# A change to a kernel

A Trainium2 kernel in raw Bass. Each change is traced through the code before it is run; then its result is given, and at the end why.

## The inputs

From the reference program:

~~~python
kernel_name = 'mk_adj_preln_d4_adj_64_060e91'
~~~

The reference program's inputs, by name, type and shape:

~~~text
x: float32 [4096, 64]
adj: float32 [4096, 4096]
L0_gnn_W: float32 [64, 64]
L0_gnn_b: float32 [64]
L0_gnn_scale: float32 []
L0_gnn_Wq: float32 [64, 64]
L0_gnn_bq: float32 [64]
L0_gnn_scale_q: float32 []
L0_gnn_Wk: float32 [64, 64]
L0_gnn_bk: float32 [64]
L0_gnn_scale_k: float32 []
L0_gnn_att_bias: float32 []
L0_gnn_att_scale: float32 []
L1_gnn_weight: float32 [64, 64]
L1_gnn_bias: float32 [64]
L2_gnn_t: float32 [1]
L3_gnn_W: float32 [64, 128]
~~~

## The kernel

This version passes the check below. Parts that the changes do not touch are left out, as marked.

~~~python
from contextlib import ExitStack
import concourse.bass as bass
from concourse import mybir
F32 = mybir.dt.float32
F16 = mybir.dt.float16
BF16 = mybir.dt.bfloat16
F8 = mybir.dt.float8e4
I32 = mybir.dt.int32
I16 = mybir.dt.int16
ALU = mybir.AluOpType
ACT = mybir.ActivationFunctionType
AX = mybir.AxisListType
P = 128
LO = 2.0 ** 11
CUT = 100
BIAS = 127
EPS = 1e-5
TINY = 1e-8
# ... lines 19 to 25 stand in the diff
    CT = CH // P
    C = N // CH
    HALF = T // 2
    assert D == 64 and T == 32 and C == 8
    ctx = ExitStack()
    with ctx:
        def sb(name, shape, dt):
            return ctx.enter_context(nc.sbuf_tensor(name, shape, dt))
        def sem(name):
            return ctx.enter_context(nc.semaphore(name))
        adj8 = sb("adj8", [P, C, T, CH], F8)
        x = sb("x", [P, T, D], F32)
        feat = sb("feat", [P, T, D], F32)
        keys = sb("keys", [P, 2, N], F16)
        queries = sb("queries", [P, N], F16)
        att = sb("att", [P, 3, 2 * CH], F32)
        scratch = sb("scratch", [P, 5632], F32)
        consts = sb("consts", [P, NC_], F32)
        w0 = sb("w0", [D + 1, D], F32)
        wqk = sb("wqk", [D + 1, 2 * D], F32)
# ... lines 46 to 55 stand in the diff
        warm = sb("warm", [P, 1], F32)
        ident16 = sb("ident16", [P, P], F16)
        rank_w = sb("rank_w", [P, P], BF16)
        carry_w = sb("carry_w", [P, P], BF16)
        st = sb("st", [P, 6, HALF], F32)
        stlq = sb("stlq", [P, 6 * 2 * 16], F32)
        stp = sb("stp", [P, 6, CT], F32)
        ident = consts[:, 0:P]
        c2 = consts[:, P:P + D]
        both = consts[:, P + D:P + 2 * D]
        hilo1, hilo3 = consts[:, NC_ - 2:NC_ - 1], consts[:, NC_ - 1:NC_]
# ... lines 67 to 73 stand in the diff
        pairs_a = scratch[:, 0:2048].bitcast(F16).rearrange("p (t w) -> p t w", t=T)
        sums = scratch[:, 2048:4096].rearrange("p (r n) -> p r n", r=4)
        ysb = scratch[:, 4096:5120].rearrange("p (r t d) -> p r t d", r=4, t=CT)
        tmp_p = scratch[:, 5120:5632].rearrange("p (r t d) -> p r t d", r=2, t=CT)
        pairs_b = queries[:, :].rearrange("p (t w) -> p t w", t=T)
        rdeg = keys[:, :, :].rearrange("p a n -> p (a n)").bitcast(F32)
        att_bytes = att[:, :, :].rearrange("p r n -> p (r n)")
        NW = 8
        weights = att_bytes[:, 0:NW * CH // 2].bitcast(BF16).rearrange("p (r n) -> p r n", r=NW)
        weight_bits = att_bytes[:, 0:NW * CH // 2].bitcast(I16).rearrange("p (r n) -> p r n", r=NW)
        squares = att_bytes.rearrange("p (r n) -> p r n", r=3)
        qk_rows = squares[:, 2, :].rearrange("p (t w) -> p t w", t=QT)
        tmp_v = att_bytes[:, 2048:2560].rearrange("p (r t d) -> p r t d", r=2, t=CT)
        h_turned = att_bytes[:, 0:2 * CH].rearrange("p (r n) -> p r n", r=2)
        ps = ctx.enter_context(nc.psum_tensor("ps", [P, 8, CH], F32))
        ps_flat = ps[:, :, :].rearrange("p b n -> p (b n)")
        ps16 = ps_flat.bitcast(F16).rearrange("p (b n) -> p b n", b=8)
        x_loaded = [sem(f"x_loaded{g}") for g in range(2)]
        small_loaded = sem("small_loaded")
# ... lines 93 to 95 left out
        adj_loaded = [[sem(f"adj_loaded{c}_{h}") for h in range(2)] for c in range(C)]
        consts_cast = sem("consts_cast")
        ones_set = sem("ones_set")
        scal_spread = sem("scal_spread")
        scal_copied = sem("scal_copied")
        exps_ready = sem("exps_ready")
        z_params = sem("z_params")
# ... lines 103 to 112 stand in the diff
        h_ready = sem("h_ready")
        h_turned_ps = sem("h_turned_ps")
        h_turned_sb = sem("h_turned_sb")
        lin_ready = sem("lin_ready")
        lin_acted = sem("lin_acted")
# ... lines 118 to 121 left out
        qk_acted = sem("qk_acted")
        qk_pairs = sem("qk_pairs")
        pairs_turned = sem("pairs_turned")
        pairs_stored = sem("pairs_stored")
# ... lines 126 to 129 left out
        y_copied = [sem(f"y_copied{l}") for l in range(4)]
# ... lines 131 to 137 left out
        sum_copied = [sem(f"sum_copied{l}") for l in range(4)]
        count_ready = sem("count_ready")
        deg_read = sem("deg_read")
        deg_ready = sem("deg_ready")
        y_ready = [sem(f"y_ready{l}") for l in range(4)]
        h3_turned_ps = sem("h3_turned_ps")
        h3_turned_sb = sem("h3_turned_sb")
        out_ready = sem("out_ready")
        out_stored = sem("out_stored")
        def chunk_tiles(c):
            return slice(c * CT, (c + 1) * CT)
        L0_CHUNKS = list(range(C))[::-1]
        STEPS = T // 2
        L0 = [(c, (k + STEPS // 2) % STEPS) for c in L0_CHUNKS for k in range(STEPS)]
# ... lines 152 to 157 stand in the diff
            for by, done in ((BY_DVE[layer], node_dve[layer]), (BY_POOL[layer], node_pool[layer])):
                last = max([by.index(c) + 1 for c in chunks if c in by], default=0)
                if last:
                    eng.wait_ge(done, last)
        def chain(eng, counter):
            n = [0]
            def do(ins):
                n[0] += 1
                ins.then_inc(counter, 1)
                eng.wait_ge(counter, n[0])
            return do
        def rsqrt(eng, do, y, v, t, vh):
            do(eng.tensor_scalar(y.bitcast(I32), v.bitcast(I32), -0.5, RSQRT_SEED, ALU.mult, ALU.add))
            do(eng.tensor_scalar(vh, v, -0.5, 1.0, ALU.mult, ALU.mult))
            for _ in range(3):
                do(eng.tensor_tensor(t, y, y, ALU.mult))
                do(eng.tensor_tensor(t, t, vh, ALU.mult))
                if eng is gpsimd:
                    do(eng.tensor_scalar(t, t, 1.0, 1.5, ALU.mult, ALU.add))
# ... lines 177 to 182 stand in the diff
                return
            width = D // 2
            do(eng.tensor_tensor(work[:, :, 0:width], v[:, :, 0:width], v[:, :, width:D], ALU.add))
            while width > 2:
                width //= 2
                do(eng.tensor_tensor(work[:, :, 0:width], work[:, :, 0:width], work[:, :, width:2 * width], ALU.add))
            do(eng.tensor_tensor(total, work[:, :, 0], work[:, :, 1], ALU.add))
        def spread(v, n):
            return v.unsqueeze(2).to_broadcast([P, v.shape[1], n])
        def node_update(eng, do, layer, c, y, s, tmp, pairs, done):
            on_dve = eng is not gpsimd
            tiles = chunk_tiles(c)
            X, H = x[:, tiles, :], feat[:, tiles, :]
            a, b = tmp[:, 0], tmp[:, 1]
            if layer == 0:
# ... lines 198 to 201 left out
                do(eng.tensor_scalar(s[:, 0], s[:, 0], FLT_MAX, 0.0, ALU.min, ALU.max))
                do(eng.tensor_tensor(s[:, 0], s[:, 0], s[:, 1], ALU.add))
# ... lines 204 to 209 left out
            else:
# ... lines 211 to 213 left out
                if on_dve:
                    do(eng.scalar_tensor_tensor(X, H, -0.1, X, ALU.mult, ALU.add))
                    do(eng.tensor_tensor(X, X, spread(s[:, 0], D), ALU.add))
                else:
                    do(eng.tensor_scalar(b, H, -0.1, 1.0, ALU.mult, ALU.mult))
                    do(eng.tensor_tensor(b, b, spread(s[:, 0], D), ALU.add))
                    do(eng.tensor_tensor(X, X, b, ALU.add))
            row_sum(eng, do, s[:, 0], X, a)
            if on_dve:
                do(eng.scalar_tensor_tensor(a, spread(s[:, 0], D), -1.0 / D, X, ALU.mult, ALU.add))
            else:
                do(eng.tensor_scalar(s[:, 0], s[:, 0], -1.0 / D, 1.0, ALU.mult, ALU.mult))
                do(eng.tensor_tensor(a, X, spread(s[:, 0], D), ALU.add))
            do(eng.tensor_tensor(b, a, a, ALU.mult))
            row_sum(eng, do, s[:, 1], b, b)
            do(eng.tensor_scalar(s[:, 1], s[:, 1], 1.0 / D, EPS, ALU.mult, ALU.add))
            rsqrt(eng, do, s[:, 2], s[:, 1], s[:, 3], s[:, 4])
            h = H if layer > 0 else b
            if on_dve:
                do(eng.scalar_tensor_tensor(h, a, 0.0, spread(s[:, 2], D), ALU.max, ALU.mult))
            else:
                do(eng.tensor_scalar(a, a, FLT_MAX, 0.0, ALU.min, ALU.max))
                do(eng.tensor_tensor(h, a, spread(s[:, 2], D), ALU.mult))
# ... lines 237 to 242 stand in the diff
        block = ctx.enter_context(nc.Block())
        @block.sync
        def _(sp):
# ... lines 246 to 252 stand in the diff
            for c in range(C):
                sp.wait_ge(out_ready, c + 1)
                sp.dma_start(outr[:, chunk_tiles(c), :], x[:, chunk_tiles(c), :]).then_inc(out_stored, 16)
            sp.wait_ge(out_stored, 16 * C)
        @block.gpsimd
        def _(pool):
            for c in L0_CHUNKS:
                for h in (1, 0):
                    dst = adj8[:, c, h * HALF:(h + 1) * HALF, :].rearrange("p b n -> p (b n)")
                    src = adj_in[:, c, h * HALF * CH:(h + 1) * HALF * CH]
# ... lines 263 to 291 stand in the diff
                    n = L0_CHUNKS.index(c) if layer == 0 else c
                    pool.wait_ge(y_copied[layer], n + 1)
                    node_update(pool, do, layer, c, ysb[:, n % 4], stp, tmp_p, pairs, node_pool[layer])
        @block.scalar
        def _(act):
# ... lines 297 to 314 stand in the diff
                act.activation(turned[0:D, u // 2, (u % 2) * QT * P:(u % 2 + 1) * QT * P],
                               ps_flat[0:D, (u % 2) * QT * P:(u % 2 + 1) * QT * P], ACT.Copy).then_inc(sb_sem, 1)
            def lorentz_inputs(view, sq, times, ready, n, acted):
                act.wait_ge(ready, n + 1)
                act.activation(times, view[..., 0], ACT.Sigmoid).then_inc(acted, 1)
# ... lines 320 to 330 stand in the diff
                               stq[:, 0, u % 2, :].rearrange("p (t s) -> p t s", s=2),
# ... lines 332 to 341 stand in the diff
            for u in range(2, 4):
                turned_to_sb(u, h_turned_ps, h_turned_sb)
            feat_inputs(1)
            for u in range(2):
                turned_to_sb(u, f_turned_ps, f_turned_sb)
# ... lines 347 to 361 stand in the diff
                    act.wait_ge(z_ready, n + 1)
                    z = ps[:, 2 * (n % 3):2 * (n % 3) + 2, :]
                    act.activation(z, z, ACT.Sigmoid, scale=zscale[:, :], bias=zbias[:, :]).then_inc(sig_ready, 1)
                if n >= STEPS and n % STEPS == 2 or n == len(L0) + 2:
                    i = (n - 3) // STEPS
                    act.wait_ge(att_used, (i + 1) * STEPS)
                    act.activation(sums[:, i % 4, :], ps[:, 6 + i % 2, :], ACT.Copy).then_inc(sum_copied[0], 1)
                if n >= STEPS and n % STEPS == 4 or n == len(L0) + 4:
# ... lines 370 to 373 left out
                    act.activation(ysb[:, i % 4], ps[:, 6 + i % 2, 0:CT * D].rearrange("p (t d) -> p t d", d=D),
                                   ACT.Copy).then_inc(y_copied[0], 1)
            for r in range(2):
                for n in range(r * len(L1) // 2, (r + 1) * len(L1) // 2):
                    if n % 2 == 0:
# ... lines 379 to 381 left out
                        act.activation(weight_bits[:, n % NW, :], ps[:, L1[n][2] % ROUND, :], ACT.Relu)\
                           .then_inc(weight_act, 1)
                for q in range(ROUND):
                    c = r * ROUND + q
                    act.wait_ge(weight_used, (r + 1) * len(L1) // 2 - ROUND + q + 1)
                    act.activation(sums[:, q, :], ps[:, 4 + q, :], ACT.Copy).then_inc(sum_copied[1], 1)
                for q in range(ROUND):
# ... lines 389 to 394 left out
                    act.activation(ysb[:, c % 4], ps[:, q, 0:CT * D].rearrange("p (t d) -> p t d", d=D), ACT.Copy).then_inc(y_copied[1], 1)
            for c in range(C):
                act.wait_ge(sum_ready[2], c + 1)
                act.activation(sums[:, c % 4, :], ps[:, c % OPEN, :], ACT.Copy).then_inc(sum_copied[2], 1)
# ... lines 399 to 403 left out
                act.activation(ysb[:, c % 4], ps[:, 6 + c % 2, 0:CT * D].rearrange("p (t d) -> p t d", d=D),
                               ACT.Copy).then_inc(y_copied[2], 1)
            for c in range(C):
                act.wait_ge(h3_turned_ps, c + 1)
                if c >= 2:
                    act.wait_ge(y_ready[3], c - 1)
                act.activation(h_turned[0:D, c % 2, :], ps[0:D, 6, :], ACT.Copy).then_inc(h3_turned_sb, 1)
        @block.tensor
# ... lines 412 to 418 stand in the diff
                if n:
                    pe.wait_ge(free_sem, n)
                for t in range(QT):
                    at = u % 2 * QT + t
                    last = pe.transpose(ps_flat[0:D, at * P:(at + 1) * P], feat[:, (1 - u // 2) * GT + at, :], ident)
                last.then_inc(ps_sem, 1)
            def linear(u):
                pe.wait_ge(h_turned_sb, u + 1)
                for t in range(QT):
                    at = u % 2 * QT + t
                    last = pe.matmul(ps[:, 4 + u, t * D:(t + 1) * D], turned[0:D + 1, u // 2, at * P:(at + 1) * P],
                                     w0[:, :], start=t == 0, stop=True, skip_group_check=True)
                last.then_inc(lin_ready, 1)
            def linear_qk(u):
                pe.wait_ge(f_turned_sb, u + 1)
# ... lines 434 to 440 stand in the diff
                                     turned[0:D + 1, u // 2, (u % 2 * QT + t) * P:(u % 2 * QT + t + 1) * P],
                                     wqk[:, :], start=t % 4 == 0, stop=True, skip_group_check=True)
                last.then_inc(qk_ready, 1)
            def turn_pairs(u):
                pe.wait_ge(qk_pairs, u + 1)
                if u == 0:
                    pe.wait_ge(f_turned_sb, 4)
                for m, at in enumerate((D, 0, 3 * D)):
# ... lines 449 to 460 stand in the diff
            turn(2, h_ready, h_turned_ps, h_turned_sb, 1)
            turn(3, h_ready, h_turned_ps, h_turned_sb, 2)
            linear(2)
            linear(3)
            turn(0, feat_ready, f_turned_ps, h_turned_sb, 3)
            turn(1, feat_ready, f_turned_ps, h_turned_sb, 4)
            linear_qk(0)
# ... lines 468 to 487 stand in the diff
                last.then_inc(y_ready[layer], 1)
            LAG = 2
            for n in range(len(L0) + LAG + 4):
                if n < len(L0):
                    c, k = L0[n]
                    if n == 0:
                        pe.wait_ge(pairs_stored, 3 * T // QT)
                    if n >= 3:
                        pe.wait_ge(att_ready, n - 2)
                    for h in range(2):
                        z = ps[:, 2 * (n % 3) + h, :]
                        j = slice((2 * k + h) * P, (2 * k + h + 1) * P)
                        q = queries[:, c * CH:(c + 1) * CH]
                        pe.matmul(z, keys[:, 0, j], q, start=True, stop=False)
                        last = pe.matmul(z, keys[:, 1, j], q, start=False, stop=True)
                    last.then_inc(z_ready, 1)
                if LAG <= n < len(L0) + LAG:
# ... lines 505 to 507 left out
                    if first and i >= 2:
                        pe.wait_ge(y_copied[0], i - 1)
                    pe.wait_ge(att_ready, m + 1)
                    for h in range(2):
                        last = pe.matmul(ps[h * D:(h + 1) * D, 6 + i % 2, :], feat[:, 2 * k + h, :],
                                         att[:, m % 3, h * CH:(h + 1) * CH], start=first,
                                         stop=m % STEPS == STEPS - 1)
                    last.then_inc(att_used, 1)
# ... lines 516 to 520 left out
            for r in range(2):
                for s in range(HALF1 + LAG):
                    if s < HALF1:
# ... lines 524 to 528 left out
                        if r == 1 and s < ROUND:
                            pe.wait_ge(y_copied[1], s + 1)
                        pe.matmul(ps[:, q, :], rank_w[:, :], adj8[:, c, b, :], start=b == T - 1, stop=True,
                                  skip_group_check=True).then_inc(rank_ready, 1)
                    if s >= LAG:
# ... lines 534 to 540 left out
                        last = pe.matmul(ps[:, q, :], carry_w[:, :], adj8[:, c, b, :], start=False, stop=True,
                                         skip_group_check=True)
                        if b == 0:
                            last.then_inc(count_ready, 1)
                        if r == 0 and b % CT == CT - 1:
                            wait_updated(pe, 0, [b // CT])
                        if r == 0 and b == T - 1:
                            pe.wait_ge(y_copied[0], C)
                        if r == 1 and b == T - 1:
                            pe.wait_ge(sum_copied[1], ROUND)
                        last = pe.matmul(ps[:, 4 + q, :], pairs_a[:, b, :], weights[:, n % NW, :], start=b == T - 1,
                                         stop=b == 0)
                        last.then_inc(weight_used, 1)
                for q in range(ROUND):
                    if q == 0:
                        pe.wait_ge(deg_read, r * ROUND + ROUND)
                    combine(1, r * ROUND + q, q, q)
            def aggregate(layer, pairs, c, blocks, first, final):
                for b in blocks:
                    last = pe.matmul(ps[:, c % OPEN, :], pairs[:, b, :], adj8[:, c, b, :],
                                     start=first and b == blocks[0], stop=final and b == blocks[-1])
                if final:
                    last.then_inc(sum_ready[layer], 1)
# ... lines 564 to 570 stand in the diff
                        if a == 0 and layer == 2:
                            pe.wait_ge(y_copied[1], C)
                        if a == 0 and layer == 3:
                            pe.wait_ge(sum_copied[2], c + 1 + (OPEN if c < C - OPEN else 0))
                        aggregate(layer, pairs, c, chunk_blocks(a, b), a == 0, False)
# ... lines 576 to 643 stand in the diff
                sq = squares[:, u % 2, :].rearrange("p (t s d) -> p t s d", s=2, d=D)
                dve.wait_ge(qk_acted, 2 * u + 2)
                dve.tensor_reduce(stq[:, 1, u % 2, :].rearrange("p (t s) -> p t s", s=2), sq[:, :, :, 1:D],
                                  AX.X, ALU.add).then_inc(qk_summed, 1)
            def queries_keys(u):
                lin = ps_flat[:, (4 + 2 * (u % 2)) * CH:(6 + 2 * (u % 2)) * CH]\
# ... lines 650 to 678 stand in the diff
                    dve.wait_ge(adj_loaded[c][1 if 2 * k >= HALF else 0], 16)
                if n >= 3:
                    dve.wait_ge(att_used, n - 2)
                dve.tensor_tensor(att[:, n % 3, :].rearrange("p (h i) -> p h i", h=2),
                                  ps[:, 2 * (n % 3):2 * (n % 3) + 2, :],
                                  adj8[:, c, 2 * k:2 * k + 2, :], ALU.mult).then_inc(att_ready, 1)
            for r in range(2):
                for n in range(r * len(L1) // 2, (r + 1) * len(L1) // 2):
                    if n % 2 == 1:
                        dve.wait_ge(rank_ready, n + 1)
                        if n >= NW:
# ... lines 690 to 711 stand in the diff
                    if c >= 4:
# ... lines 713 to 718 stand in the diff
                    X = x[:, chunk_tiles(m), :]
                    dve.scalar_tensor_tensor(X, ps[:, 7, 0:CT * D].rearrange("p (t d) -> p t d", d=D), 0.0, X,
                                             ALU.max, ALU.add).then_inc(out_ready, 1)
def kernel(**inputs):
    import numpy as np
    import concourse.bacc as bacc
    from concourse.bass_utils import run_bass_kernel_spmd
    a = {k: np.asarray(v) for k, v in inputs.items()}
    N, D = a["x"].shape
    T, C = N // 128, 8
    consts = np.zeros((128, NC_), np.float32)
    consts[:, 0:128] = np.eye(128)
    consts[:, 128:192] = np.concatenate([np.eye(D), np.eye(D) * 2.0 ** -11])
    j = np.arange(128)
    rank = 128.0 * (100.0 * np.eye(128) - (j[:, None] > j[None, :]))
    consts[:, 192:256] = np.concatenate([np.eye(D)] * 2)
    consts[:, 256] = np.where(j < D, 2.0 ** 27, 2.0 ** 16)
    consts[:, 257] = np.where(j < D, 1.0, 2.0 ** -11)
    W3 = a["L3_gnn_W"]
    arrays = {
        "x_in": np.ascontiguousarray(a["x"]),
        "adj_in": np.ascontiguousarray(
            a["adj"].T.reshape(T, 128, C, N // C).transpose(1, 2, 0, 3)).reshape(128, C, T * (N // C)),
        "w0_in": np.concatenate([a["L0_gnn_W"].T, a["L0_gnn_b"][None]]),
# ... lines 743 to 752 stand in the diff
        "rank_in": np.concatenate([rank, -128.0 - rank], axis=1).astype(np.float32),
    }
# ... lines 755 to 758 left out
    gnn_program(nc, *args, out)
    r = run_bass_kernel_spmd(nc, [arrays], core_ids=[0])
    return r.results[0]["out"]
~~~

## The check

Each version is built for the chip and then run in the instruction-level simulator with its race detector on. The run must end, and the outputs must be finite and agree with the reference within bounds. A version can fail by a data race, a semaphore race, a deadlock, NaN or inf, wrong values, a read of memory that it has not written, or a refusal by the build. The simulator fills memory that was never written with NaN and refuses most reads of bytes that still belong to an earlier tile.

## Change 1, to the kernel above

~~~diff
--- before.py
+++ after.py
@@ -19,7 +19,7 @@
 FLT_MAX = 3.4028235e38
 RSQRT_SEED = float(0x5F3759DF)
 NC_ = P + 2 * 64 + 2
-def gnn_program(nc, x_in, adj_in, w0_in, wqk_in, scalars_in, w1_in, bias1_in, w3h_in, w3n_in, consts_in, rank_in, out):
+def gnn_program(nc, x_in, adj_in, w0_in, wqk_in, scalars_in, w1_in, w3h_in, w3n_in, consts_in, rank_in, out):
     N, D = x_in.shape
     T = N // P
     CH = 512
@@ -46,10 +46,9 @@
         c1 = sb("c1", [P, D], F32)
         c3 = sb("c3", [P, D], F32)
         w3h = sb("w3h", [D, D], F32)
-        bias1 = sb("bias1", [1, D], F32)
-        scal_row = sb("scal_row", [1, 5], F32)
+        scal_row = sb("scal_row", [1, 5 + D], F32)
         ones_row = sb("ones_row", [1, P], F32)
-        scal = sb("scal", [P, 5], F32)
+        scal = sb("scal", [P, 5 + D], F32)
         exps = sb("exps", [P, 3], F32)
         zscale = sb("zscale", [P, 1], F32)
         zbias = sb("zbias", [P, 1], F32)
@@ -67,7 +66,8 @@
         GT = HALF
         QT = 8
         turned = scratch[:, 0:4096].rearrange("p (r n) -> p r n", r=2)
-        pair_rows = scratch[:, 4096:5376].bitcast(F16).rearrange("p (t w) -> p t w", t=QT)
+        pair_rows = [scratch[:, at:at + 5 * D // 2 * QT].bitcast(F16).rearrange("p (t w) -> p t w", t=QT)
+                     for at in (4096, 0)]
         rank_f32 = scratch[:, 4096:4352]
         stl = scratch[:, 5376:5568].rearrange("p (k t) -> p k t", k=6)
         stq = stlq[:, :].rearrange("p (k r t) -> p k r t", k=6, r=2)
@@ -103,10 +103,10 @@
         dve_step = sem("dve_step")
         pool_step = sem("pool_step")
         ln_squares = sem("ln_squares")
-        lin_summed = sem("lin_summed")
         lin_factor = sem("lin_factor")
         qk_summed = sem("qk_summed")
-        qk_factor = sem("qk_factor")
+        qk_factor_dve = sem("qk_factor_dve")
+        qk_factor_pool = sem("qk_factor_pool")
         qk_rows_ready = sem("qk_rows_ready")
         high_ready = sem("high_ready")
         ln_centred = sem("ln_centred")
@@ -152,6 +152,7 @@
         ROUND = C // 2
         L1 = [(r, b, r * ROUND + q) for r in range(2) for b in range(T)[::-1] for q in range(ROUND)]
         OPEN = 6
+        QK_POOL = [1, 3]
         BY_DVE = {0: [], 1: [4, 5, 6], 2: [0, 1, 3, 4, 6, 7]}
         BY_POOL = {0: L0_CHUNKS, 1: [0, 1, 2, 3, 7], 2: [2, 5]}
         def wait_updated(eng, layer, chunks):
@@ -177,6 +178,22 @@
                     do(eng.tensor_tensor(y, y, t, ALU.mult))
                 else:
                     do(eng.scalar_tensor_tensor(y, t, 1.5, y, ALU.add, ALU.mult))
+        def lorentz_factor(eng, do, S, scale_times, done):
+            scale_times(eng, do, S)
+            do(eng.tensor_tensor(S[2], S[0], S[0], ALU.mult))
+            do(eng.tensor_scalar(S[2], S[2], 1.0, -1.0, ALU.mult, ALU.add))
+            do(eng.tensor_scalar(S[1], S[1], FLT_MAX, TINY, ALU.min, ALU.max))
+            do(eng.tensor_tensor(S[1], S[1], S[2], ALU.mult))
+            rsqrt(eng, do, S[3], S[1], S[4], S[5])
+            eng.tensor_tensor(S[3], S[3], S[2], ALU.mult).then_inc(done, 1)
+        def feature_times(eng, do, S):
+            do(eng.tensor_scalar(S[0], S[0], exps[:, 0:1], 1.1, ALU.mult, ALU.add))
+        def qk_times(eng, do, S):
+            times = S[0].rearrange("p (t s) -> p t s", s=2)
+            do(eng.tensor_tensor(times, times, exps[:, 1:3].unsqueeze(1).to_broadcast([P, QT, 2]), ALU.mult))
+            do(eng.tensor_scalar(S[0], S[0], 1.0, 1.1, ALU.mult, ALU.add))
+        def qk_stats(u):
+            return [stq[:, k, u % 2, :] for k in range(6)]
         def row_sum(eng, do, total, v, work):
             if eng is not gpsimd:
                 do(eng.tensor_reduce(total, v, AX.X, ALU.add))
@@ -237,6 +254,8 @@
             hi, lo = pairs[:, tiles, 0:D], pairs[:, tiles, D:2 * D]
             do(eng.tensor_scalar(hi, h, 1.0, 1.0, ALU.mult, ALU.mult))
             do(eng.tensor_tensor(a, h, hi, ALU.subtract))
+            if layer == 0:
+                do(eng.tensor_tensor(X, X, scal[:, 5:5 + D].unsqueeze(1).to_broadcast([P, CT, D]), ALU.add))
             eng.tensor_scalar(lo, a, LO, 1.0, ALU.mult, ALU.mult).then_inc(done, 1)
             eng.wait_ge(done, (BY_DVE if on_dve else BY_POOL)[layer].index(c) + 1)
         gpsimd = nc.gpsimd
@@ -246,7 +265,7 @@
             xr = x_in.rearrange("(t p) d -> p t d", p=P)
             for g in (1, 0):
                 sp.dma_start(x[:, g * GT:(g + 1) * GT, :], xr[:, g * GT:(g + 1) * GT, :]).then_inc(x_loaded[g], 16)
-            for dst, src in ((w0, w0_in), (wqk, wqk_in), (rank_f32, rank_in), (c1, w1_in), (bias1, bias1_in),
+            for dst, src in ((w0, w0_in), (wqk, wqk_in), (rank_f32, rank_in), (c1, w1_in),
                              (w3h, w3h_in), (c3, w3n_in)):
                 sp.dma_start(dst[:, :], src).then_inc(small_loaded, 16)
             outr = out.rearrange("(t p) d -> p t d", p=P)
@@ -263,29 +282,10 @@
                     pool.dma_start(dst, src, max_dma_last_dim=2048).then_inc(adj_loaded[c][h], 16)
             assert pool is gpsimd
             do = chain(pool, pool_step)
-            def lorentz_factor(S, scale_times):
-                scale_times()
-                do(pool.tensor_tensor(S[2], S[0], S[0], ALU.mult))
-                do(pool.tensor_scalar(S[2], S[2], 1.0, -1.0, ALU.mult, ALU.add))
-                do(pool.tensor_scalar(S[1], S[1], FLT_MAX, TINY, ALU.min, ALU.max))
-                do(pool.tensor_tensor(S[1], S[1], S[2], ALU.mult))
-                rsqrt(pool, do, S[3], S[1], S[4], S[5])
             pool.wait_ge(exps_ready, 1)
-            for g in range(2):
-                S = [stl[:, k, g * GT:(g + 1) * GT] for k in range(6)]
-                pool.wait_ge(lin_summed, g + 1)
-                lorentz_factor(S, lambda: do(pool.tensor_scalar(S[0], S[0], exps[:, 0:1], 1.1, ALU.mult, ALU.add)))
-                pool.tensor_tensor(S[3], S[3], S[2], ALU.mult).then_inc(lin_factor, 1)
-            for u in range(4):
-                S = [stq[:, k, u % 2, :] for k in range(6)]
-                def scale_times():
-                    both_times = S[0].rearrange("p (t s) -> p t s", s=2)
-                    do(pool.tensor_tensor(both_times, both_times,
-                                          exps[:, 1:3].unsqueeze(1).to_broadcast([P, QT, 2]), ALU.mult))
-                    do(pool.tensor_scalar(S[0], S[0], 1.0, 1.1, ALU.mult, ALU.add))
+            for u in QK_POOL:
                 pool.wait_ge(qk_summed, u + 1)
-                lorentz_factor(S, scale_times)
-                pool.tensor_tensor(S[3], S[3], S[2], ALU.mult).then_inc(qk_factor, 1)
+                lorentz_factor(pool, do, qk_stats(u), qk_times, qk_factor_pool)
             pool.wait_ge(pairs_stored, 3 * T // QT)
             for layer, pairs in ((0, pairs_a), (1, pairs_b), (2, pairs_a)):
                 for c in BY_POOL[layer]:
@@ -297,18 +297,16 @@
             act.dma_start(scal_row[:, :], scalars_in).then_inc(scal_loaded, 16)
             act.dma_start(consts[:, :], consts_in).then_inc(consts_loaded, 16)
             act.wait_ge(scal_spread, 1)
-            act.activation(scal[:, :], ps[:, 7, 0:5], ACT.Copy).then_inc(scal_copied, 1)
+            act.activation(scal[:, :], ps[:, 7, 0:5 + D], ACT.Copy).then_inc(scal_copied, 1)
             act.wait_ge(scal_copied, 1)
             act.activation(exps[:, :], scal[:, 0:3], ACT.Exp).then_inc(exps_ready, 1)
             act.wait_ge(exps_ready, 1)
             act.activation(warm[:, :], scal[:, 0:1], ACT.Sigmoid).then_inc(warmed, 1)
             for g in range(2):
                 act.wait_ge(ln_centred, g + 1)
-                if g:
-                    act.wait_ge(h_ready, 1)
                 for q in range(2):
                     tiles = slice((1 - g) * GT + q * QT, (1 - g) * GT + (q + 1) * QT)
-                    act.activation(squares[:, 0, q * QT * D:(q + 1) * QT * D].rearrange("p (t d) -> p t d", d=D),
+                    act.activation(squares[:, g, q * QT * D:(q + 1) * QT * D].rearrange("p (t d) -> p t d", d=D),
                                    feat[:, tiles, :], ACT.Square).then_inc(ln_squares, 1)
             def turned_to_sb(u, ps_sem, sb_sem):
                 act.wait_ge(ps_sem, u + 1)
@@ -320,11 +318,11 @@
                 act.activation(sq, view, ACT.Square).then_inc(acted, 1)
             def feat_inputs(g):
                 lin = ps_flat[:, (4 + 2 * g) * CH:(6 + 2 * g) * CH].rearrange("p (t d) -> p t d", d=D)
-                lorentz_inputs(lin, squares[:, 1 + g, :].rearrange("p (t d) -> p t d", d=D),
+                lorentz_inputs(lin, squares[:, (2 + g) % 3, :].rearrange("p (t d) -> p t d", d=D),
                                stl[:, 0, g * GT:(g + 1) * GT], lin_ready, 2 * g + 1, lin_acted)
             def qk_inputs(u):
                 if u >= 2:
-                    act.wait_ge(qk_pairs, u - 1)
+                    act.wait_ge(qk_rows_ready, u - 1)
                 lin = ps_flat[:, (4 + 2 * (u % 2)) * CH:(6 + 2 * (u % 2)) * CH]
                 lorentz_inputs(lin.rearrange("p (t s d) -> p t s d", s=2, d=D),
                                squares[:, u % 2, :].rearrange("p (t s d) -> p t s d", s=2, d=D),
@@ -332,10 +330,17 @@
                                qk_ready, u, qk_acted)
             def high_halves(u):
                 act.wait_ge(qk_rows_ready, u + 1)
-                if u:
-                    act.wait_ge(pairs_turned, 3 * u)
-                act.activation(pair_rows[:, :, D:2 * D], qk_rows[:, :, D:2 * D], ACT.Copy).then_inc(high_ready, 1)
-                act.activation(pair_rows[:, :, 3 * D:4 * D], qk_rows[:, :, 0:D], ACT.Copy).then_inc(high_ready, 1)
+                if u >= 2:
+                    act.wait_ge(pairs_turned, 3 * (u - 1))
+                rows = pair_rows[u % 2]
+                act.activation(rows[:, :, D:2 * D], qk_rows[:, :, D:2 * D], ACT.Copy).then_inc(high_ready, 1)
+                act.activation(rows[:, :, 3 * D:4 * D], qk_rows[:, :, 0:D], ACT.Copy).then_inc(high_ready, 1)
+            def store_pairs(u):
+                tiles = (1 - u // 2) * GT + u % 2 * QT
+                cols = slice(tiles * P, (tiles + QT) * P)
+                for m, dst in enumerate((keys[:, 0, cols], keys[:, 1, cols], queries[:, cols])):
+                    act.wait_ge(pairs_turned, 3 * u + m + 1)
+                    act.activation(dst, ps16[:, m, :], ACT.Copy).then_inc(pairs_stored, 1)
             for u in range(2):
                 turned_to_sb(u, h_turned_ps, h_turned_sb)
             feat_inputs(0)
@@ -347,15 +352,16 @@
             qk_inputs(0)
             for u in range(2, 4):
                 turned_to_sb(u, f_turned_ps, f_turned_sb)
-            for u in range(4):
-                if u + 1 < 4:
-                    qk_inputs(u + 1)
+            qk_inputs(1)
+            high_halves(0)
+            qk_inputs(2)
+            high_halves(1)
+            store_pairs(0)
+            qk_inputs(3)
+            store_pairs(1)
+            for u in (2, 3):
                 high_halves(u)
-                tiles = (1 - u // 2) * GT + u % 2 * QT
-                cols = slice(tiles * P, (tiles + QT) * P)
-                for m, dst in enumerate((keys[:, 0, cols], keys[:, 1, cols], queries[:, cols])):
-                    act.wait_ge(pairs_turned, 3 * u + m + 1)
-                    act.activation(dst, ps16[:, m, :], ACT.Copy).then_inc(pairs_stored, 1)
+                store_pairs(u)
             act.wait_ge(z_params, 1)
             for n in range(len(L0) + 5):
                 if n < len(L0):
@@ -412,7 +418,7 @@
         def _(pe):
             pe.wait_ge(scal_loaded, 16)
             pe.wait_ge(ones_set, 1)
-            pe.matmul(ps[:, 7, 0:5], ones_row[:, :], scal_row[:, :], start=True, stop=True).then_inc(scal_spread, 1)
+            pe.matmul(ps[:, 7, 0:5 + D], ones_row[:, :], scal_row[:, :], start=True, stop=True).then_inc(scal_spread, 1)
             pe.wait_ge(scal_copied, 1)
             def turn(u, ready, ps_sem, free_sem, n):
                 pe.wait_ge(ready, u // 2 + 1)
@@ -434,7 +440,7 @@
                 if u < 2:
                     pe.wait_ge(feat_ready, u + 1)
                 else:
-                    pe.wait_ge(qk_pairs, u - 1)
+                    pe.wait_ge(qk_rows_ready, u - 1)
                 for t in range(QT):
                     b = 4 + 2 * (u % 2) + t // 4
                     last = pe.matmul(ps[:, b, (t % 4) * P:(t % 4 + 1) * P],
@@ -449,12 +455,12 @@
                     if u:
                         pe.wait_ge(pairs_stored, 3 * (u - 1) + m + 1)
                     for t in range(QT):
-                        last = pe.transpose(ps16[:, m, t * P:(t + 1) * P], pair_rows[:, t, at:at + P], ident16[:, :])
+                        last = pe.transpose(ps16[:, m, t * P:(t + 1) * P], pair_rows[u % 2][:, t, at:at + P], ident16[:, :])
                     last.then_inc(pairs_turned, 1)
             pe.wait_ge(consts_loaded, 16)
             turn(0, h_ready, h_turned_ps, None, 0)
             turn(1, h_ready, h_turned_ps, None, 0)
-            pe.wait_ge(small_loaded, 16 * 7)
+            pe.wait_ge(small_loaded, 16 * 6)
             pe.wait_ge(ones_set, 3)
             linear(0)
             linear(1)
@@ -468,20 +474,18 @@
             turn(2, feat_ready, f_turned_ps, f_turned_sb, 1)
             turn(3, feat_ready, f_turned_ps, f_turned_sb, 2)
             linear_qk(1)
-            for u in range(4):
+            linear_qk(2)
+            turn_pairs(0)
+            linear_qk(3)
+            for u in (1, 2, 3):
                 turn_pairs(u)
-                if u + 2 < 4:
-                    linear_qk(u + 2)
             def combine(layer, c, slot, bank):
                 pe.wait_ge(sum_copied[layer], c + 1)
                 for t in range(CT):
                     y = ps[:, bank, t * D:(t + 1) * D]
                     w = {0: both, 1: c1[:, :], 2: c2, 3: c3[:, :]}[layer]
-                    last = pe.matmul(y, sums[:, slot, t * P:(t + 1) * P], w, start=t == 0, stop=layer in (0, 2),
+                    last = pe.matmul(y, sums[:, slot, t * P:(t + 1) * P], w, start=t == 0, stop=layer != 3,
                                      skip_group_check=True)
-                    if layer == 1:
-                        last = pe.matmul(y, ones_row[:, :], bias1[:, :], start=False, stop=True,
-                                         skip_group_check=True)
                     if layer == 3:
                         last = pe.matmul(y, h_turned[0:D, c % 2, t * P:(t + 1) * P], w3h[:, :], start=False,
                                          stop=True, skip_group_check=True)
@@ -564,7 +568,8 @@
             def chunk_blocks(a, b):
                 return list(range(a * CT, b * CT))
             for layer, pairs in ((2, pairs_b), (3, pairs_a)):
-                segments = [(0, 4), (4, 6), (6, 8)]
+                segments = [(0, 4), (4, 5), (5, 6), (6, 7), (7, 8)] if layer == 2 else \
+                    [(0, 2), (2, 3), (3, 4), (4, 5), (5, 6), (6, 7), (7, 8)]
                 for a, b in segments[:-1]:
                     wait_updated(pe, layer - 1, range(a, b))
                     for c in range(OPEN):
@@ -576,68 +581,87 @@
                 a, b = segments[-1]
                 wait_updated(pe, layer - 1, range(a, b))
                 for c in range(C + 1):
-                    if c < C:
-                        if c < OPEN:
-                            aggregate(layer, pairs, c, chunk_blocks(a, b), False, True)
+                    if c < OPEN:
+                        aggregate(layer, pairs, c, chunk_blocks(a, b), False, True)
+                    elif c < C:
+                        pe.wait_ge(sum_copied[layer], c - OPEN + 1)
+                        aggregate(layer, pairs, c, chunk_blocks(0, b), True, True)
+                    if layer == 3 and c < C:
+                        if c == 0:
+                            pe.wait_ge(y_copied[2], C)
                         else:
-                            pe.wait_ge(sum_copied[layer], c - OPEN + 1)
-                            aggregate(layer, pairs, c, chunk_blocks(0, b), True, True)
+                            pe.wait_ge(h3_turned_sb, c)
+                        for t in range(CT):
+                            last = pe.transpose(ps[0:D, 6, t * P:(t + 1) * P], feat[:, c * CT + t, :], ident)
+                        last.then_inc(h3_turned_ps, 1)
                     if c >= 1:
                         m = c - 1
-                        if layer == 2:
-                            if m >= 2:
-                                pe.wait_ge(y_copied[2], m - 1)
-                            combine(2, m, m % 4, 6 + m % 2)
-                        else:
-                            if m == 0:
-                                pe.wait_ge(y_copied[2], C)
-                            for t in range(CT):
-                                last = pe.transpose(ps[0:D, 6, t * P:(t + 1) * P], feat[:, m * CT + t, :], ident)
-                            last.then_inc(h3_turned_ps, 1)
+                        if layer == 2 and m >= 2:
+                            pe.wait_ge(y_copied[2], m - 1)
+                        if layer == 3:
                             pe.wait_ge(h3_turned_sb, m + 1)
                             if m:
                                 pe.wait_ge(out_ready, m)
-                            combine(3, m, m % 4, 7)
+                        combine(layer, m, m % 4, 7 if layer == 3 else 6 + m % 2)
         @block.vector
         def _(dve):
             do = chain(dve, dve_step)
             dve.memset(ones_row[:, :], 1.0).then_inc(ones_set, 1)
             for r in range(2):
                 dve.memset(turned[D:D + 1, r, :], 1.0).then_inc(ones_set, 1)
-            for g in range(2):
+            def rows_of(g):
                 tiles = slice((1 - g) * GT, (2 - g) * GT)
-                X, H = x[:, tiles, :], feat[:, tiles, :]
+                return x[:, tiles, :], feat[:, tiles, :]
+            def x_sum(g):
                 dve.wait_ge(x_loaded[1 - g], 16)
-                do(dve.tensor_reduce(st[:, 1, 0:GT], X, AX.X, ALU.add))
-                dve.scalar_tensor_tensor(H, spread(st[:, 1, 0:GT], D), -1.0 / D, X, ALU.mult, ALU.add)\
+                do(dve.tensor_reduce(stl[:, g, 0:GT], rows_of(g)[0], AX.X, ALU.add))
+            def centre(g):
+                X, H = rows_of(g)
+                dve.scalar_tensor_tensor(H, spread(stl[:, g, 0:GT], D), -1.0 / D, X, ALU.mult, ALU.add)\
                    .then_inc(ln_centred, 1)
+            def variance(g):
                 dve.wait_ge(ln_squares, 2 * g + 2)
-                sq = squares[:, 0, :].rearrange("p (t d) -> p t d", d=D)
-                do(dve.tensor_reduce(st[:, 2, 0:GT], sq, AX.X, ALU.add))
-                do(dve.tensor_scalar(st[:, 2, 0:GT], st[:, 2, 0:GT], 1.0 / D, EPS, ALU.mult, ALU.add))
-                rsqrt(dve, do, st[:, 3, 0:GT], st[:, 2, 0:GT], st[:, 4, 0:GT], st[:, 5, 0:GT])
-                dve.scalar_tensor_tensor(H, H, 0.0, spread(st[:, 3, 0:GT], D), ALU.max, ALU.mult)\
+                sq = squares[:, g, :].rearrange("p (t d) -> p t d", d=D)
+                do(dve.tensor_reduce(st[:, 2, :], sq, AX.X, ALU.add))
+                do(dve.tensor_scalar(st[:, 2, :], st[:, 2, :], 1.0 / D, EPS, ALU.mult, ALU.add))
+            def normalise(g):
+                rsqrt(dve, do, st[:, 3, :], st[:, 2, :], st[:, 4, :], st[:, 5, :])
+                H = rows_of(g)[1]
+                dve.wait_ge(ln_centred, g + 1)
+                dve.scalar_tensor_tensor(H, H, 0.0, spread(st[:, 3, :], D), ALU.max, ALU.mult)\
                    .then_inc(h_ready, 1)
+            x_sum(0)
+            centre(0)
+            x_sum(1)
+            variance(0)
+            centre(1)
+            normalise(0)
+            dve.wait_ge(h_ready, 1)
+            variance(1)
+            normalise(1)
             dve.wait_ge(exps_ready, 1)
             do(dve.reciprocal(zscale[:, :], scal[:, 4:5]))
             do(dve.tensor_scalar(zscale[:, :], zscale[:, :], 2.0, None, ALU.mult))
             dve.tensor_tensor(zbias[:, :], zscale[:, :], scal[:, 3:4], ALU.add).then_inc(z_params, 1)
-            dve.wait_ge(small_loaded, 16 * 7)
+            dve.wait_ge(small_loaded, 16 * 6)
             dve.wait_ge(consts_loaded, 16)
             dve.tensor_copy(ident16[:, :], ident).then_inc(consts_cast, 1)
             dve.tensor_copy(rank_w[:, :], rank_f32[:, 0:P]).then_inc(consts_cast, 1)
             dve.tensor_copy(carry_w[:, :], rank_f32[:, P:2 * P]).then_inc(consts_cast, 1)
             dve.tensor_scalar(c1[:, :], c1[:, :], hilo1, None, ALU.mult).then_inc(consts_cast, 1)
             dve.tensor_scalar(c3[:, :], c3[:, :], hilo3, None, ALU.mult).then_inc(consts_cast, 1)
+            def feature_stats(g):
+                return [stl[:, k, g * GT:(g + 1) * GT] for k in range(6)]
             def sum_squares(g):
-                sq = squares[:, 1 + g, :].rearrange("p (t d) -> p t d", d=D)
+                sq = squares[:, (2 + g) % 3, :].rearrange("p (t d) -> p t d", d=D)
                 dve.wait_ge(lin_acted, 2 * g + 2)
-                dve.tensor_reduce(stl[:, 1, g * GT:(g + 1) * GT], sq[:, :, 1:D], AX.X, ALU.add).then_inc(lin_summed, 1)
+                do(dve.tensor_reduce(feature_stats(g)[1], sq[:, :, 1:D], AX.X, ALU.add))
+                lorentz_factor(dve, do, feature_stats(g), feature_times, lin_factor)
+                dve.wait_ge(lin_factor, g + 1)
             def features(g):
                 lin = ps_flat[:, (4 + 2 * g) * CH:(6 + 2 * g) * CH].rearrange("p (t d) -> p t d", d=D)
                 F = feat[:, (1 - g) * GT:(2 - g) * GT, :]
                 dve.wait_ge(h_turned_ps, 2 * g + 2)
-                dve.wait_ge(lin_factor, g + 1)
                 do(dve.tensor_tensor(F, lin, spread(stl[:, 3, g * GT:(g + 1) * GT], D), ALU.mult))
                 dve.tensor_copy(F[:, :, 0], stl[:, 0, g * GT:(g + 1) * GT]).then_inc(feat_ready, 1)
             def qk_sum_squares(u):
@@ -650,29 +674,35 @@
                     .rearrange("p (t s d) -> p t s d", s=2, d=D)
                 times, factors = (stq[:, k, u % 2, :].rearrange("p (t s) -> p t s", s=2) for k in (0, 3))
                 rows = qk_rows.rearrange("p t (s d) -> p t s d", s=2)
-                dve.wait_ge(qk_factor, u + 1)
+                if u in QK_POOL:
+                    dve.wait_ge(qk_factor_pool, QK_POOL.index(u) + 1)
+                else:
+                    lorentz_factor(dve, do, qk_stats(u), qk_times, qk_factor_dve)
+                    dve.wait_ge(qk_factor_dve, u // 2 + 1)
                 do(dve.tensor_tensor(rows, lin, factors.unsqueeze(3).to_broadcast([P, QT, 2, D]), ALU.mult))
                 do(dve.tensor_scalar(rows[:, :, 0, 0], times[:, :, 0], -1.0, None, ALU.mult))
                 dve.tensor_copy(rows[:, :, 1, 0], times[:, :, 1]).then_inc(qk_rows_ready, 1)
             def low_halves(u):
-                klo, khi, klo2, qhi, qlo = (pair_rows[:, :, m * D:(m + 1) * D] for m in range(5))
+                klo, khi, klo2, qhi, qlo = (pair_rows[u % 2][:, :, m * D:(m + 1) * D] for m in range(5))
                 dve.wait_ge(high_ready, 2 * u + 2)
                 do(dve.tensor_tensor(klo, qk_rows[:, :, D:2 * D], khi, ALU.subtract))
                 do(dve.tensor_tensor(qlo, qk_rows[:, :, 0:D], qhi, ALU.subtract))
                 dve.tensor_copy(klo2, klo).then_inc(qk_pairs, 1)
-            sum_squares(0)
-            sum_squares(1)
-            features(0)
-            features(1)
+            for g in range(2):
+                sum_squares(g)
+                features(g)
             qk_sum_squares(0)
-            for u in range(4):
-                if u + 1 < 4:
-                    if u + 1 < 2:
-                        qk_sum_squares(u + 1)
-                queries_keys(u)
-                low_halves(u)
-                if 2 <= u + 2 < 4:
-                    qk_sum_squares(u + 2)
+            queries_keys(0)
+            qk_sum_squares(1)
+            low_halves(0)
+            qk_sum_squares(2)
+            queries_keys(1)
+            low_halves(1)
+            queries_keys(2)
+            qk_sum_squares(3)
+            low_halves(2)
+            queries_keys(3)
+            low_halves(3)
             for n, (c, k) in enumerate(L0):
                 dve.wait_ge(sig_ready, n + 1)
                 if n < 2 * STEPS or k % (STEPS // 2) == 0:
@@ -690,22 +720,24 @@
                             dve.wait_ge(weight_used, n - NW + 1)
                         dve.tensor_scalar(weight_bits[:, n % NW, :], ps[:, L1[n][2] % ROUND, :], 0.0, None, ALU.max)\
                            .then_inc(weight_dve, 1)
+                        if r == 1:
+                            w = ROUND * CH // (len(L1) // 4)
+                            at = (n - len(L1) // 2) // 2 * w
+                            dve.wait_ge(deg_read, ROUND)
+                            dve.reciprocal(rdeg[:, at:at + w], rdeg[:, at:at + w]).then_inc(deg_ready, 1)
                 for q in range(ROUND):
                     c = r * ROUND + q
                     dve.wait_ge(count_ready, c + 1)
                     dve.tensor_scalar(rdeg[:, c * CH:(c + 1) * CH], ps[:, q, :], -1.0 / P, 1.0, ALU.mult, ALU.max)\
                        .then_inc(deg_read, 1)
-                dve.wait_ge(deg_read, (r + 1) * ROUND)
-                for q in range(ROUND):
-                    c = r * ROUND + q
-                    dve.reciprocal(rdeg[:, c * CH:(c + 1) * CH], rdeg[:, c * CH:(c + 1) * CH]).then_inc(deg_ready, 1)
             for layer, pairs in ((1, pairs_b), (2, pairs_a)):
                 for c in BY_DVE[layer]:
                     dve.wait_ge(y_copied[layer], c + 1)
                     node_update(dve, do, layer, c, ysb[:, c % 4], st[:, :, 0:CT], tmp_v, pairs, node_dve[layer])
-            dve.wait_ge(deg_ready, C)
+            SLICES = len(L1) // 4
             for c in range(C + 1):
                 if c < C:
+                    dve.wait_ge(deg_ready, SLICES + max(0, c - ROUND + 1))
                     dve.wait_ge(sum_ready[3], c + 1)
                     if c == 0:
                         dve.wait_ge(y_ready[2], C)
@@ -713,6 +745,9 @@
                         dve.wait_ge(y_ready[3], c - 3)
                     dve.tensor_tensor(sums[:, c % 4, :], ps[:, c % OPEN, :], rdeg[:, c * CH:(c + 1) * CH], ALU.mult)\
                        .then_inc(sum_copied[3], 1)
+                    if c < ROUND:
+                        at = (c + ROUND) * CH
+                        dve.reciprocal(rdeg[:, at:at + CH], rdeg[:, at:at + CH]).then_inc(deg_ready, 1)
                 if c >= 1:
                     m = c - 1
                     dve.wait_ge(y_ready[3], m + 1)
@@ -743,10 +778,10 @@
         "wqk_in": np.concatenate([
             np.concatenate([a["L0_gnn_Wq"].T, a["L0_gnn_bq"][None]]),
             np.concatenate([a["L0_gnn_Wk"].T, a["L0_gnn_bk"][None]])], axis=1),
-        "scalars_in": np.stack([a[k] for k in (
-            "L0_gnn_scale", "L0_gnn_scale_q", "L0_gnn_scale_k", "L0_gnn_att_bias", "L0_gnn_att_scale")])[None],
+        "scalars_in": np.concatenate([np.stack([a[k] for k in (
+            "L0_gnn_scale", "L0_gnn_scale_q", "L0_gnn_scale_k", "L0_gnn_att_bias", "L0_gnn_att_scale")]),
+            a["L1_gnn_bias"]])[None],
         "w1_in": np.concatenate([a["L1_gnn_weight"]] * 2),
-        "bias1_in": a["L1_gnn_bias"][None],
         "w3h_in": np.ascontiguousarray(W3[:, :D].T),
         "w3n_in": np.concatenate([W3[:, D:].T] * 2),
         "consts_in": consts,
~~~

### Trace

1. Hunks in order:
- Signature and `bias1` go; `scal_row`/`scal` widen to 69 columns.
- `pair_rows` becomes two views, scratch 4096:5376 and 0:1280.
- `lin_summed` goes; `qk_factor` splits into two semaphores; `QK_POOL = [1, 3]`.
- `lorentz_factor` serves both engines. Pool layer 0 adds the bias columns to X.
- `small_loaded` falls to 6 loads.
- The pool stops computing feature factors.
- ACT: LN squares go to `squares[:, g]`, feature squares to `squares[:, (2+g)%3]`; qk stages reorder and `store_pairs` appears.
- PE: bank 7 spread is 69 wide, `linear_qk`/`turn_pairs` reorder, the bias matmul goes, aggregation segments are finer, and layer 3 transposes move one trip earlier.
- DVE: LN is interleaved through `stl`, each feature sum is followed by `features(g)`, qk stages reorder, and `rdeg` reciprocals are sliced.
- Host: the bias joins `scalars_in`.

2. Scalars. The host concatenates 5 + 64 values, `[None]` makes [1, 69], and the DMA fills all of `scal_row`. The matmul writes 276 bytes per partition in bank 7 and ACT copies the same columns. The sync list has w0, wqk, rank, c1, w3h and c3: six loads, matching `16 * 6`. This closes.

3. LN interleave. `x_sum(0)` and `x_sum(1)` write `stl[:, 0, 0:16]` and `stl[:, 1, 0:16]`, each waited by `do`. `centre(0)` takes `ln_centred` to 1, ACT squares into `squares[:, 0]`, and `variance(0)` waits `ln_squares` 2. `centre(1)` releases squares into row 1. `normalise(0)` rewrites H after its squares were read. `dve.wait_ge(h_ready, 1)` precedes `variance(1)`, so the `st` rows are free. ACT's first later write to `stl[:, 0, 0:16]` follows `lin_ready` 2, which follows `h_ready` 1. No conflict here.

4. Pair buffers. Can `pair_rows[1]` at scratch 0:1280 destroy `turned` too early? That range is in `turned` r=0, read by `linear_qk(0)` and `linear_qk(1)`. ACT writes it in `high_halves(1)` after `qk_rows_ready` 2, which descends from `qk_ready` 2. Units 2 and 3 use 2048:4096. `high_halves(2)` waits `pairs_turned` 3 and `high_halves(3)` waits 6, freeing slots 0 and 1. Closed.

5. The `squares` rows are rotated, so each reuse needs a reader-to-writer order. `feat_inputs(0)` writes row 2, unused until then; `sum_squares(0)` reads it before DVE writes `qk_rows` there. `feat_inputs(1)` writes row 0 after `lin_ready` 4, which descends from `h_ready` 2, after `variance(0)`. The next writer of row 0 is `qk_inputs(0)`, because `squares[:, u % 2, :]` with u=0 is row 0. Is it ordered after `sum_squares(1)` reads row 0?

6. The reader now runs from `for g in range(2): sum_squares(g); features(g)`. DVE's sequence is reduce row 2, factor 0, `features(0)` raising `feat_ready` to 1, wait `lin_acted` 4, reduce `squares[:, 0, :]`, factor 1, then `features(1)` raising `feat_ready` to 2. The row 0 read therefore follows `feat_ready` = 1 and precedes `feat_ready` = 2.

7. The writer's chain: ACT runs `feat_inputs(1)`, `turned_to_sb(0)` and `turned_to_sb(1)` on `f_turned_ps`, then `qk_inputs(0)`. The `if u >= 2` wait is skipped and `lorentz_inputs` waits only `qk_ready` 1. PE raises that in `linear_qk(0)`, whose waits are `f_turned_sb` 1 and, from `pe.wait_ge(feat_ready, u + 1)`, `feat_ready` 1. Before it, `turn(0, feat_ready, ...)` and `turn(1, feat_ready, ...)` need `feat_ready` u//2+1 = 1 and `h_turned_sb` 3 and 4. Nothing asks for `feat_ready` 2, `lin_factor` 2 or any `dve_step`.

8. Could bank reuse supply the missing order? `linear_qk(0)` writes banks 4 and 5, read by `features(0)` and covered by `feat_ready` 1. The g=1 product sits in banks 6 and 7, which only `linear_qk(1)` reuses, with `feat_ready` 2. The f turns write banks 0 and 1, guarded by ACT's copies. So no PSUM dependency brings in `sum_squares(1)`. ACT's Square into `squares[:, 0, :]` and DVE's reduce of it are unordered. The Trainium skill's architecture page says engines run in parallel and synchronize only through semaphores. PE and ACT have sixteen transposes, two copies, eight matmuls and a sigmoid to do first, so values would probably survive; the order is still absent. Before the change, the g=1 squares were in row 2 and `qk_inputs(0)` used row 0, and both sums came before `features(0)`.

9. Remaining qk schedule. `qk_inputs(2)` waits `qk_rows_ready` 1, after `qk_sum_squares(0)` read row 0 and `queries_keys(0)` read slot 0. `queries_keys(1)` follows `low_halves(0)`, which waited `high_ready` 2, so `qk_rows` is free. PE's `linear_qk(3)` needs `qk_rows_ready` 2, raised without it; `qk_inputs(3)` follows `store_pairs(0)`, which needs `qk_pairs` 1, already raised. The pool takes `qk_factor_pool` 1 and 2 for u=1 and 3; DVE takes 1 and 2 for u=0 and 2. No cycle.

10. Tail. `len(L1)` is 256, so r=1 has 64 odd trips with w = 32, covering 2048 columns. The final loop asks for `deg_ready` 64 for c up to 3, 65 at c=4 and 68 at c=7; four reciprocals in c=0..3 give 68. Layer 3 transposes for c wait `h3_turned_sb` c before overwriting bank 6, and ACT's `h_turned` slot reuse waits `y_ready[3]` c-1. The bias reaches X before layer 0's `done`. These hold.

11. Weighing: the build, counts and numbers look sound. The fault met is the unordered pair on `squares` row 0, ACT's Square in `qk_inputs(0)` against DVE's reduce in `sum_squares(1)`, missing from the semaphore graph on every schedule. The race detector is expected to stop the run there.

Verdict before the run: it fails with a data race (chance of passing: 8 in 100).

### Result

The version failed with a data race.

~~~text
RaceCondition: Single-core race (core 0)
WRITE(att) without proper synchronization with prior op READ(att) which is DVE instruction #64, but this WRITE is only synchronized with DVE instructions through #63.
Prior Instruction I-5922 : DVE TensorReduce wait:S[lin_acted]>=4 out=[dt.float32@scratch_set+5424:[[5632, 128], [1, 16]]] in=[dt.float32@att_set+1:[[3072, 128], [64, 16], [1, 63]]] op=AluOpType.add axis=AxisListType.X  update:S[dve_step]++1
Current Instruction I-1800 : ACT Activation out=[dt.float32@att_set:[[3072, 128], [1, 1024]]] in=[dt.float32@ps_set+2048:[[4096, 128], [1, 1024]], 0, 1, 0] func=ActivationFunctionType.Square  update:S[qk_acted]++1
~~~

## Trying a fix

Steps 5 to 8 already found this. The prior READ, DVE #64 waiting `lin_acted` 4, is the reduce in `sum_squares(1)`; the current WRITE of 1024 columns at `att_set` offset 0, raising `qk_acted`, is ACT's Square in `qk_inputs(0)`, ordered only through DVE #63. It needs `lin_factor` 2 first.

~~~diff
--- before.py
+++ after.py
@@ -322,4 +322,6 @@
                                stl[:, 0, g * GT:(g + 1) * GT], lin_ready, 2 * g + 1, lin_acted)
             def qk_inputs(u):
+                if u == 0:
+                    act.wait_ge(lin_factor, 2)
                 if u >= 2:
                     act.wait_ge(qk_rows_ready, u - 1)
~~~

`lin_factor` reaches 2 only after the row 0 reduce and the chained `dve_step` waits, so the Square is ordered behind it. No cycle arises: `sum_squares(1)` needs `lin_acted` 4, which ACT raises in `feat_inputs(1)`, and `features(0)` needs only `h_turned_ps` 2. Row 1 is covered by `h_ready` 2, and rows 0 and 1 are later covered by `qk_rows_ready`. The remaining risk is a second fault in the reordered stages or the tail that this race hid. Chance of passing: 88 in 100.

The patched version passed the check.

The run confirms that the wait for `lin_factor` 2 orders the reported pair; a chip run was not made. The patch cures the fault. It asks slightly more than the read needs: the count rises after the whole g=1 factor chain, and the wait also holds back the Sigmoid, which does not touch row 0. By the code, placing the wait between Sigmoid and Square for u=0 would free the Sigmoid; no run tested that.

## Why change 1 failed

The deciding rule, which the Trainium skill's architecture page states, is that engines are ordered only by semaphores, and unsynced access to the same memory is a real hazard. The message names the pair that lacks such an order. Before the change `feat_ready` 1 already implied both reduces, since `sum_squares(1)` preceded `features(0)`, and the g=1 squares had row 2 besides. A chip is exposed too; whether the overlap would occur is not run.

The trace in hindsight. The forecast before the run was right; step 7 decided it by following `qk_ready` 1 back to `feat_ready` 1.

Two side claims in step 8 are false. "The f turns write banks 0 and 1": `at = u % 2 * QT + t` runs 0 to 15 over the two turns, 2048 columns, so banks 0 to 3. "which only `linear_qk(1)` reuses": `linear_qk(3)` also writes banks 6 and 7, as do the later layer 0 sums. Neither adds an order before `qk_inputs(0)`.

The patched version leaves the schedules in steps 9 and 10 as they were and passed, so no second fault was hidden there that the check could see. Step 8's "values would probably survive" is not run.

To carry over. When a producer loop is interleaved so that a semaphore rises before the later half's scratch read, and scratch rows are renumbered too, trace each row's next writer back to its waits and check that the value waited for comes after that row's last read.
